# A change to a kernel

A Trainium2 kernel in Tile for eight cores. Each change is traced through the code before it is run; then its result is given, and at the end why.

## The inputs

From the reference program:

~~~python
kernel_name = 'mk_adj_preln_d2_adj_r2_20bb8a'
~~~

The reference program's inputs, by name, type and shape, before any split over the cores:

~~~text
x: bfloat16 [8, 1024, 128]
adj: bfloat16 [1024, 1024]
L0_gnn_Ws: bfloat16 [3, 128, 128]
L0_gnn_bias: bfloat16 [128]
L1_gnn_weight_1: bfloat16 [128, 128, 7]
~~~

## The kernel

This version passes the check below.

~~~python
from concourse import bass, mybir
from concourse.libnrt import (
    TRN2_NUM_CORES_PER_NODE as NODE,
    PhysicalAddress,
    get_dma_mask_from_physical,
    logical_to_physical_core_id,
)
BF = mybir.dt.bfloat16
F32 = mybir.dt.float32
ALU = mybir.AluOpType
ACTF = mybir.ActivationFunctionType
ENG = mybir.EngineType
P = 128
EPS = 1e-5
FLT_MIN = 1.1754944e-38
def input_shard_spec():
    return {"x": (("core_a", "core_b", "hbm"), None, None), "adj": ("hbm", None)}
def kernel(tc, ins, outs):
    nc = tc.nc
    out = outs[0]
    x_in, adj = ins["x"], ins["adj"]
    w0_in, bias_in, w1_in = ins["L0_gnn_Ws"], ins["L0_gnn_bias"], ins["L1_gnn_weight_1"]
    with (
        tc.sbuf_pool(name="sb", bufs=1) as sb,
        tc.psum_pool(name="mmp", bufs=1) as pp,
    ):
        def ps_mm(shape=(P, 512), dt=F32):
            return pp.tile(list(shape), dt, name="mm", tag="mm", bufs=5)
        def ps_tr(shape=(P, 512), dt=F32):
            return pp.tile(list(shape), dt, name="tr", tag="tr", bufs=3)
        x = sb.tile([P, 2, 4, P], BF, name="x")
        x_r = x_in[0].rearrange("(h p c) f -> h p c f", h=2, c=4)
        arow = [sb.tile([P, 1024], BF, name=f"arow{c}") for c in range(4)]
        adj_r = adj.rearrange("(p c) n -> p c n", c=4)
        bias = sb.tile([P, P], BF, name="bias")
        w0 = sb.tile([P, 3, P], BF, name="w0")
        w12 = w0[:, 1:3, :]
        w1 = sb.tile([P, P, 7], BF, name="w1")
        nc.sync.dma_start(out=x[:, 0], in_=x_r[0])
        nc.scalar.dma_start(out=x[:, 1], in_=x_r[1])
        nc.sync.dma_start(out=arow[0][:], in_=adj_r[:, 0, :])
        nc.scalar.dma_start(out=arow[1][:], in_=adj_r[:, 1, :])
        nc.sync.dma_start(out=arow[2][:], in_=adj_r[:, 2, :])
        nc.scalar.preload_act_table(ACTF.Sqrt)
        nc.sync.dma_start(out=bias[:], in_=bias_in.rearrange("(a f) -> a f", a=1).broadcast_to([P, P]))
        nc.sync.dma_start(out=arow[3][:], in_=adj_r[:, 3, :])
        nc.sync.dma_start(out=w0[:], in_=w0_in.rearrange("k f o -> f k o"))
        half_a = nc.scalar.partition_id() % 2
        half_v = nc.vector.partition_id() % 2
        half_g = nc.gpsimd.partition_id() % 2
        ident = sb.tile([P, P], BF, name="ident")
        nc.vector.memset(ident[:], 0.0)
        nc.gpsimd.affine_select(out=ident[:], in_=ident[:], compare_op=ALU.not_equal, fill=1.0,
                                base=0, pattern=[[-1, P]], channel_multiplier=1)
        center = sb.tile([P, P], BF, name="center")
        nc.vector.memset(center[:], -1.0 / P)
        nc.gpsimd.affine_select(out=center[:], in_=center[:], compare_op=ALU.not_equal, fill=1.0 - 1.0 / P,
                                base=0, pattern=[[-1, P]], channel_multiplier=1)
        offd = sb.tile([P, P], BF, name="offd")
        nc.vector.memset(offd[:], 1.0)
        nc.gpsimd.affine_select(out=offd[:], in_=offd[:], compare_op=ALU.not_equal, fill=0.0,
                                base=0, pattern=[[-1, P]], channel_multiplier=1)
        epst = sb.tile([P, 1], F32, name="epst")
        nc.vector.memset(epst[:], EPS)
        ones = sb.tile([P, 1], BF, name="ones")
        nc.vector.memset(ones[:], 1.0)
        warm = sb.tile([P, 512], BF, name="warm")
        nc.vector.memset(warm[:], 0.0)
        def warm_mm(n):
            wps = ps_tr()
            for _ in range(n):
                nc.tensor.matmul(wps[:], lhsT=warm[:, 0:P], rhs=warm[:], start=True, stop=True)
        warm_mm(4)
        at = [sb.tile([P, 8, P], BF, name=f"at{k}") for k in range(8)]
        dm = [sb.tile([P, P], BF, name=f"dm{k}") for k in range(8)]
        gdp = [sb.tile([P, 2, 2, P], BF, name=f"gd{q}") for q in range(4)]
        gd = [gdp[k // 2][:, k % 2] for k in range(8)]
        dd = [sb.tile([P, 2], F32, name=f"dd{q}") for q in range(4)]
        dsc = sb.tile([P, 3, 8], F32, name="dsc")
        dtmp = sb.tile([P, 2, 4], F32, name="dtmp")
        base = [sb.tile([P, 4, P], F32, name=f"base{s}") for s in range(2)]
        x1 = [sb.tile([P, 2, P], F32, name=f"x1{q}") for q in range(4)]
        h0T = sb.tile([P, 8, P], BF, name="h0T")
        xT = sb.tile([P, 8, P], BF, name="xT")
        xb = sb.tile([P, 2, 4, P], F32, name="xb")
        h1T = [sb.tile([P, 2, P], BF, name=f"h1T{q}") for q in range(4)]
        u, cc_, t_, s_ = ([sb.tile([P, 2, P], BF, name=f"{n}{q}") for q in range(4)] for n in "ucts")
        gat = [sb.tile([P, 8, 2, P], BF, name=f"gat{q}") for q in range(4)]
        def blk(m, n, masked):
            if m == n and masked:
                return dm[m][:]
            return at[m][:, (n % 4) + (0 if m // 4 == n // 4 else 4), :]
        class Norm:
            def __init__(self, src, n, tag):
                self.src, self.n = src, n
                self.st = sb.tile([P, n, 6], F32, name=f"st{tag}")
                self.mv = sb.tile([P, n, 2], F32, name=f"mv{tag}")
                self.rs = sb.tile([P, n], F32, name=f"rs{tag}")
                self.nm = sb.tile([P, n], F32, name=f"nm{tag}")
                self.z = sb.tile([P, n, P], BF, name=f"z{tag}")
            def stats(self, c0, c1):
                for c in range(c0, c1):
                    nc.vector.bn_stats(out=self.st[:, c, :], in_=self.src(c))
            def aggr(self):
                for c in range(self.n):
                    nc.vector.bn_aggr(out=self.mv[:, c, :], in_=self.st[:, c, :])
                nc.scalar.activation(out=self.rs[:], in_=self.mv[:, :, 1], func=ACTF.Sqrt, bias=epst[:])
            def scale(self, step):
                if step == 0:
                    nc.vector.reciprocal(self.rs[:], self.rs[:])
                else:
                    nc.vector.scalar_tensor_tensor(out=self.nm[:], in0=self.mv[:, :, 0], scalar=-1.0, in1=self.rs[:],
                                                   op0=ALU.mult, op1=ALU.mult)
            def norm(self, cs, eng):
                for c in cs:
                    if eng == "s":
                        nc.scalar.activation(out=self.z[:, c, :], in_=self.src(c), func=ACTF.Identity,
                                             scale=self.rs[:, c:c + 1], bias=self.nm[:, c:c + 1])
                    else:
                        e = nc.vector if eng == "v" else nc.gpsimd
                        e.tensor_scalar(out=self.z[:, c, :], in0=self.src(c), scalar1=self.rs[:, c:c + 1],
                                        scalar2=self.nm[:, c:c + 1], op0=ALU.mult, op1=ALU.add)
            def transpose(self, tr):
                for c in range(self.n):
                    nc.tensor.transpose(tr[:, c, :], self.z[:, c, :], ident[:])
        shared = [at[k][:] for k in range(4, 8)] + [dd[2][:], dd[3][:]] + [gat[q][:] for q in range(4)]
        with tc.collective(replica_groups=[list(range(8))], shared_outs=shared, sems=14) as cc, tc.manual_schedule():
            def transpose_rows(c):
                tr = ps_mm((P, 8, P), BF)
                src = arow[c][:].rearrange("p (h n j) -> p h j n", h=2, j=4)
                for k in range(8):
                    nc.tensor.transpose(tr[:, k, :], src[:, k // 4, k % 4, :], ident[:])
                return tr
            def evac_rows(c, tr, eng):
                for side in range(2):
                    h = half_v if eng == "v" else half_a
                    off = h * 4 if side == 0 else 4 - h * 4
                    copy = nc.vector.tensor_copy if eng == "v" else nc.scalar.copy
                    copy(at[c][:, 4 * side:4 * side + 4, :], tr[:, bass.ds(off, 4), :])
            def mask_own(c, eng):
                eng.tensor_tensor(out=dm[c][:], in0=at[c][:, c, :], in1=offd[:], op=ALU.mult)
            def send_rows():
                for arm in tc.SwitchCoreId([ENG.Pool], n=NODE):
                    pa = PhysicalAddress.from_phys(arm.pa.phys ^ 1)
                    msgs = [(at[4 + c], at[c], c) for c in range(4)]
                    msgs.insert(3, (dd[2], dd[0], 4))
                    msgs.append((dd[3], dd[1], 5))
                    for dst, src, i in msgs:
                        cc.remote_dma(dst[:], src[:], remote_sem=cc.sems[i], pid=pa.pnc, routing_id=pa.rid,
                                      dma_engine_mask=0xFFFF)
            def recv_rows(c):
                cc.wait_inc(cc.sems[c], 16, acquire=[at[4 + c][:]])
            def mask_rows(c):
                nc.vector.tensor_tensor(out=dm[4 + c][:], in0=at[4 + c][:, c, :], in1=offd[:], op=ALU.mult)
            def deg_mm(kp):
                deg = ps_tr((P, 2), F32)
                for cl in range(2):
                    k = 2 * kp + cl
                    order = [n for n in range(8) if n != k] + [k]
                    for i, n in enumerate(order):
                        nc.tensor.matmul(deg[:, cl:cl + 1], lhsT=blk(k, n, True), rhs=ones[:], start=(i == 0), stop=(i == 7))
                return deg
            def deg_safe(kp, deg):
                b = dtmp[:, 1, 2 * kp:2 * kp + 2]
                nc.vector.tensor_scalar(out=b, in0=deg[:], scalar1=FLT_MIN, scalar2=None, op0=ALU.max)
                nc.scalar.activation(out=b, in_=b, func=ACTF.Sqrt)
            def deg_scale(kp, deg):
                b = dtmp[:, 1, 2 * kp:2 * kp + 2]
                nc.vector.reciprocal(b, b)
                nc.vector.scalar_tensor_tensor(out=dd[kp][:], in0=deg[:], scalar=0.0, in1=b, op0=ALU.is_gt, op1=ALU.mult)
            def with_rstd(kp):
                cs = slice(2 * kp, 2 * kp + 2)
                nc.vector.tensor_tensor(out=dsc[:, 0, cs], in0=dd[kp][:], in1=rstd[:, cs], op=ALU.mult)
            def deg_late(kp):
                cs = slice(2 * kp, 2 * kp + 2)
                nc.vector.tensor_scalar(out=dsc[:, 1, cs], in0=dd[kp][:], scalar1=-1.0, scalar2=None, op0=ALU.mult)
                nc.vector.scalar_tensor_tensor(out=dsc[:, 2, cs], in0=dd[kp][:], scalar=-2.0, in1=dd[kp][:], op0=ALU.mult, op1=ALU.mult)
            def products(kp):
                cw = ps_mm((P, 2, 2, P))
                for cl in range(2):
                    k = 2 * kp + cl
                    nc.tensor.matmul(cw[:, cl].rearrange("p a f -> p (a f)"), lhsT=h0T[:, k, :],
                                     rhs=w12.rearrange("p k o -> p (k o)"), start=True, stop=True)
                return cw
            def scale_products(kp, cw, eng):
                cs = slice(2 * kp, 2 * kp + 2)
                if eng == "v":
                    nc.vector.tensor_tensor(out=gdp[kp][:].rearrange("p c a f -> p c (a f)"), in0=cw[:].rearrange("p c a f -> p c (a f)"),
                                            in1=dsc[:, 0, cs].rearrange("p (c f) -> p c f", f=1).broadcast_to([P, 2, 2 * P]), op=ALU.mult)
                    return
                for cl in range(2):
                    k = 2 * kp + cl
                    if eng[cl] == "s":
                        nc.scalar.activation(out=gd[k], in_=cw[:, cl], func=ACTF.Copy, scale=dsc[:, 0, k:k + 1])
            def base_mm(s):
                pb = ps_tr()
                for c in range(4):
                    nc.tensor.matmul(pb[:, c * P:(c + 1) * P], lhsT=h0T[:, 4 * s + c, :], rhs=w0d[:], start=(c == 0), stop=(c == 3),
                                     skip_group_check=True)
                return pb
            def base_scale(s, pb):
                for c in range(4):
                    k = 4 * s + c
                    nc.scalar.activation(out=base[s][:, c, :], in_=pb[:, c * P:(c + 1) * P], func=ACTF.Copy, scale=rstd[:, k:k + 1])
            def base_add(s):
                nc.vector.tensor_tensor(out=base[s][:], in0=base[s][:], in1=xb[:, s], op=ALU.add)
            class Stage:
                def __init__(self, vec, masked, pre=None):
                    self.vec, self.masked, self.pre = vec, masked, pre
                    self.acc = [None] * 4
                    self.left = [8 + (pre is not None)] * 8
                def _mm(self, m, lhsT, rhs):
                    q = m // 2
                    first = self.acc[q] is None
                    if first:
                        self.acc[q] = ps_mm((P, 2, P))
                    self.left[m] -= 1
                    nc.tensor.matmul(self.acc[q][:, m % 2], lhsT=lhsT, rhs=rhs, start=first, stop=(self.left[m] == 0),
                                     skip_group_check=True)
                def run(self, ms, ns):
                    for n in ns:
                        for m in ms:
                            self._mm(m, blk(m, n, self.masked), self.vec(n))
                def add_pre(self, ms):
                    for m in ms:
                        self._mm(m, h1T[m // 2][:, m % 2, :], self.pre)
            w0d = sb.tile([P, P], BF, name="w0d")
            v = sb.tile([P, 4, P], BF, name="v")
            utmp = [sb.tile([P, 2, P], F32, name=f"utmp{q}") for q in range(4)]
            st0 = sb.tile([P, 8, 6], F32, name="st0")
            mv0 = sb.tile([P, 8, 2], F32, name="mv0")
            rstd = sb.tile([P, 8], F32, name="rstd")
            def stats0(h):
                for c in range(4):
                    nc.vector.bn_stats(out=st0[:, 4 * h + c, :], in_=x[:, h, c, :])
            def xb_half(s):
                off = half_g if s == 0 else 1 - half_g
                nc.gpsimd.tensor_tensor(out=xb[:, s:s + 1], in0=x[:, bass.ds(off, 1)],
                                        in1=bias[:].rearrange("p (a b f) -> p a b f", a=1, b=1).broadcast_to([P, 1, 4, P]), op=ALU.add)
            def center_mm(s):
                pc = ps_tr()
                nc.tensor.matmul(pc[:], lhsT=center[:], rhs=xT[:, 4 * s:4 * s + 4].rearrange("p c n -> p (c n)"), start=True, stop=True)
                return pc
            def center_relu(s, pc):
                nc.scalar.activation(out=h0T[:, 4 * s:4 * s + 4].rearrange("p c n -> p (c n)"), in_=pc[:], func=ACTF.Relu)
            def aggr0(ks):
                for k in ks:
                    nc.vector.bn_aggr(out=mv0[:, k, :], in_=st0[:, k, :])
            sd0 = sb.tile([P, 8], F32, name="sd0")
            xps = ps_tr((P, 8, P), BF)
            for k in range(8):
                nc.tensor.transpose(xps[:, k, :], x[:, k // 4, k % 4, :], ident[:])
            stats0(0)
            nc.vector.tensor_copy(xT[:, 0:4], xps[:, bass.ds(half_v * 4, 4)])
            nc.scalar.copy(xT[:, 4:8], xps[:, bass.ds(4 - half_a * 4, 4)])
            stats0(1)
            aggr0(range(4))
            tr0 = transpose_rows(0)
            pc0 = center_mm(0)
            evac_rows(0, tr0, "s")
            center_relu(0, pc0)
            tr1 = transpose_rows(1)
            pc1 = center_mm(1)
            evac_rows(1, tr1, "v")
            mask_own(0, nc.vector)
            mask_own(1, nc.vector)
            tr2 = transpose_rows(2)
            evac_rows(2, tr2, "s")
            center_relu(1, pc1)
            aggr0(range(4, 8))
            tr3 = transpose_rows(3)
            d0 = deg_mm(0)
            evac_rows(3, tr3, "v")
            deg_safe(0, d0)
            mask_own(2, nc.vector)
            mask_own(3, nc.vector)
            nc.scalar.activation(out=sd0[:], in_=mv0[:, :, 1], func=ACTF.Sqrt, bias=epst[:])
            deg_scale(0, d0)
            for s in range(2):
                off = half_v * 4 if s == 0 else 4 - half_v * 4
                nc.vector.reciprocal(rstd[:, 4 * s:4 * s + 4], sd0[:, bass.ds(off, 4)])
            with_rstd(0)
            cw0, cw1 = products(0), products(1)
            d1 = deg_mm(1)
            warm_mm(1)
            scale_products(0, cw0, "s-")
            deg_safe(1, d1)
            scale_products(0, cw0, "-s")
            cw2 = products(2)
            nc.vector.tensor_tensor(out=w0d[:], in0=w0[:, 0, :], in1=w0[:, 2, :], op=ALU.subtract)
            G = Stage(lambda n: gd[n][:, 1, :], True)
            G.run([0, 1, 2, 3], [0])
            pb0 = base_mm(0)
            G.run([0, 1, 2, 3], [1])
            deg_scale(1, d1)
            with_rstd(1)
            send_rows()
            for c in range(3):
                recv_rows(c)
            cc.wait_inc(cc.sems[4], 16, acquire=[dd[2][:]])
            recv_rows(3)
            cc.wait_inc(cc.sems[5], 16, acquire=[dd[3][:]])
            nc.gpsimd.memset(w1[:, 0:1, :], 0.0)
            nc.sync.dma_start(out=w1[:], in_=w1_in[:])
            scale_products(1, cw1, "v")
            with_rstd(2)
            cw3 = products(3)
            scale_products(2, cw2, "ss")
            pb1 = base_mm(1)
            G.run([0, 1, 2, 3], [2, 3])
            mask_rows(0)
            mask_rows(1)
            G.run([0, 1, 2, 3], [4, 5])
            with_rstd(3)
            scale_products(3, cw3, "v")
            mask_rows(2)
            mask_rows(3)
            base_scale(0, pb0)
            base_scale(1, pb1)
            for s in range(2):
                xb_half(s)
            base_add(0)
            for k in range(3):
                nc.gpsimd.tensor_tensor(out=v[:, 3 - k, :], in0=w1[:, :, 3 - k], in1=w1[:, :, 6 - k], op=ALU.add)
            nc.gpsimd.tensor_copy(v[:, 0, :], w1[:, :, 0])
            G.run([4, 5], [0, 1, 2, 3, 4, 5])
            G.run([6, 7], [0, 1, 2, 3, 4, 5])
            for kp in range(4):
                deg_late(kp)
            def u_evac(q):
                acc = G.acc[q]
                if q % 2 == 0:
                    for cl in range(2):
                        k = 2 * q + cl
                        nc.vector.scalar_tensor_tensor(out=u[q][:, cl, :], in0=acc[:, cl], scalar=dsc[:, 2, k:k + 1],
                                                       in1=gd[k][:, 0, :], op0=ALU.mult, op1=ALU.add)
                else:
                    for cl in range(2):
                        k = 2 * q + cl
                        nc.scalar.activation(out=utmp[q][:, cl, :], in_=acc[:, cl], func=ACTF.Copy, scale=dsc[:, 2, k:k + 1])
                    eng = nc.gpsimd if q == 1 else nc.vector
                    for cl in range(2):
                        eng.tensor_tensor(out=u[q][:, cl, :], in0=utmp[q][:, cl, :], in1=gd[2 * q + cl][:, 0, :], op=ALU.add)
            for q in range(4):
                G.run([2 * q, 2 * q + 1], [6, 7])
                u_evac(q)
            def pairs(tiles):
                return lambda n: tiles[n // 2][:, n % 2, :]
            U = Stage(pairs(u), True)
            nb = [Norm(lambda c, q=q: x1[q][:, c, :], 2, f"b{q}") for q in range(4)]
            def x1_mm(ms):
                U.run(ms, [0, 1, 2, 4, 3, 5, 6, 7])
            def x1_pair(q, prev=None):
                for cl in range(2):
                    k = 2 * q + cl
                    nc.vector.scalar_tensor_tensor(out=x1[q][:, cl, :], in0=U.acc[q][:, cl], scalar=dsc[:, 1, k:k + 1],
                                                   in1=base[k // 4][:, k % 4, :], op0=ALU.mult, op1=ALU.add)
                if prev is not None:
                    nb[prev].scale(0)
                nb[q].stats(0, 1)
                if prev is not None:
                    nb[prev].scale(1)
                nb[q].stats(1, 2)
            def x1_norm(q):
                nb[q].norm([0], "s")
                nb[q].norm([1], "g")
            def h1_t(q):
                tr = ps_tr((P, 2, P), BF)
                nb[q].transpose(tr)
                nc.scalar.activation(out=h1T[q][:], in_=tr[:], func=ACTF.Relu)
            def hv3(q):
                pc = ps_tr((P, 2, P))
                for cl in range(2):
                    nc.tensor.matmul(pc[:, cl], lhsT=h1T[q][:, cl, :], rhs=v[:, 3, :], start=True, stop=True)
                nc.scalar.copy(cc_[q][:], pc[:])
            C = Stage(pairs(cc_), False, v[:, 2, :])
            everym = range(8)
            base_add(1)
            lo, hi = range(4), range(4, 8)
            x1_mm([0, 1])
            x1_pair(0)
            nb[0].aggr()
            x1_mm([2, 3])
            x1_pair(1, 0)
            x1_norm(0)
            nb[1].aggr()
            x1_mm([4, 5])
            x1_mm([6])
            h1_t(0)
            x1_mm([7])
            x1_pair(2, 1)
            x1_norm(1)
            hv3(0)
            nb[2].aggr()
            h1_t(1)
            x1_pair(3, 2)
            x1_norm(2)
            C.run(lo, [0])
            C.run(hi, [0])
            hv3(1)
            nb[3].aggr()
            C.run(lo, [1])
            C.run(hi, [1])
            h1_t(2)
            nb[3].scale(0)
            nb[3].scale(1)
            x1_norm(3)
            C.run(lo, [2])
            C.run(hi, [2])
            hv3(2)
            C.run(lo, [3])
            h1_t(3)
            C.run(hi, [3])
            C.run(lo, [4])
            hv3(3)
            C.run(hi, [4])
            C.run(everym, [5])
            def copy_pair(dst, acc, q):
                if q % 2 == 0:
                    nc.scalar.copy(dst[:], acc[:])
                else:
                    nc.vector.tensor_copy(dst[:], acc[:])
            for q in range(4):
                C.add_pre([2 * q, 2 * q + 1])
                C.run([2 * q, 2 * q + 1], [6, 7])
                copy_pair(t_[q], C.acc[q], q)
            T = Stage(pairs(t_), False, v[:, 1, :])
            for q in range(4):
                T.add_pre([2 * q, 2 * q + 1])
                T.run([2 * q, 2 * q + 1], range(8))
                copy_pair(s_[q], T.acc[q], q)
            S = Stage(pairs(s_), False, v[:, 0, :])
            o_r = out.rearrange("b n f -> (b n) f")
            def finish(q):
                nc.vector.tensor_tensor(out=gat[q][:, 0], in0=S.acc[q][:], in1=x1[q][:], op=ALU.add)
            for q in range(4):
                S.add_pre([2 * q, 2 * q + 1])
                S.run([2 * q, 2 * q + 1], range(8))
                finish(q)
            for arm in tc.SwitchCoreId([ENG.Pool, ENG.SP, ENG.Activation], n=4 * NODE):
                r = arm.logical % 8
                ph = [logical_to_physical_core_id(arm.logical - r + i, arm.node_id_4, trn_type="TRN2") for i in range(8)]
                pa = PhysicalAddress.from_phys(ph[0])
                masks = [get_dma_mask_from_physical(ph[i], ph[0]) for i in range(1, 8)]
                counts = [bin(m).count("1") for m in masks]
                for q in range(4):
                    side, cols = q // 2, slice((q % 2) * 2 * P, (q % 2) * 2 * P + 2 * P)
                    if r != 0:
                        cc.remote_dma(gat[q][:, r], gat[q][:, 0], remote_sem=cc.sems[6 + 2 * q + r // 4], pid=pa.pnc,
                                      routing_id=pa.rid, dma_engine_mask=masks[r - 1])
                    else:
                        for far, eng in ((0, nc.sync), (1, nc.scalar)):
                            cc.wait_inc(cc.sems[6 + 2 * q + far], sum(counts[3:] if far else counts[:3]),
                                        acquire=[gat[q][:, 4 * far:4 * far + 4]])
                            for g in (2 * far, 2 * far + 1):
                                row = g * 2048 + side * 512
                                step = 512 if side else 1536
                                o = o_r[row:row + step + 512].rearrange("(h p c) f -> p h (c f)", c=4, p=P)
                                nh = (step + 512) // 512
                                eng.dma_start(out=o[:, 0:nh:nh - 1, cols], in_=gat[q][:, 2 * g:2 * g + 2].rearrange("p e c f -> p e (c f)"))
~~~

## The check

Each version is built for the chip and then run in the instruction-level simulator with its race detector on. The run must end, and the outputs must be finite and agree with the reference within bounds. A version can fail by a data race, a semaphore race, a deadlock, NaN or inf, wrong values, a read of memory that it has not written, or a refusal by the build. The simulator fills memory that was never written with NaN and refuses most reads of bytes that still belong to an earlier tile. Tile gives a tile its slot at its first write; tiles of one tag take their slots in the order in which the code first writes them, while other ready work may be reordered; a deadlock over slots is found when the kernel is built.

## Change 1, to the kernel above

~~~diff
--- before.py
+++ after.py
@@ -75,7 +75,7 @@
         dm = [sb.tile([P, P], BF, name=f"dm{k}") for k in range(8)]
         gdp = [sb.tile([P, 2, 2, P], BF, name=f"gd{q}") for q in range(4)]
         gd = [gdp[k // 2][:, k % 2] for k in range(8)]
-        dd = [sb.tile([P, 2], F32, name=f"dd{q}") for q in range(4)]
+        dd = [sb.tile([P, 4], F32, name=f"dd{q}") for q in range(2)]
         dsc = sb.tile([P, 3, 8], F32, name="dsc")
         dtmp = sb.tile([P, 2, 4], F32, name="dtmp")
         base = [sb.tile([P, 4, P], F32, name=f"base{s}") for s in range(2)]
@@ -123,7 +123,7 @@
             def transpose(self, tr):
                 for c in range(self.n):
                     nc.tensor.transpose(tr[:, c, :], self.z[:, c, :], ident[:])
-        shared = [at[k][:] for k in range(4, 8)] + [dd[2][:], dd[3][:]] + [gat[q][:] for q in range(4)]
+        shared = [at[k][:] for k in range(4, 8)] + [dd[1][:]] + [gat[q][:] for q in range(4)]
         with tc.collective(replica_groups=[list(range(8))], shared_outs=shared, sems=14) as cc, tc.manual_schedule():
             def transpose_rows(c):
                 tr = ps_mm((P, 8, P), BF)
@@ -143,8 +143,7 @@
                 for arm in tc.SwitchCoreId([ENG.Pool], n=NODE):
                     pa = PhysicalAddress.from_phys(arm.pa.phys ^ 1)
                     msgs = [(at[4 + c], at[c], c) for c in range(4)]
-                    msgs.insert(3, (dd[2], dd[0], 4))
-                    msgs.append((dd[3], dd[1], 5))
+                    msgs.append((dd[1], dd[0], 4))
                     for dst, src, i in msgs:
                         cc.remote_dma(dst[:], src[:], remote_sem=cc.sems[i], pid=pa.pnc, routing_id=pa.rid,
                                       dma_engine_mask=0xFFFF)
@@ -152,31 +151,26 @@
                 cc.wait_inc(cc.sems[c], 16, acquire=[at[4 + c][:]])
             def mask_rows(c):
                 nc.vector.tensor_tensor(out=dm[4 + c][:], in0=at[4 + c][:, c, :], in1=offd[:], op=ALU.mult)
-            def deg_mm(kp):
-                deg = ps_tr((P, 2), F32)
-                for cl in range(2):
-                    k = 2 * kp + cl
+            def deg_mm(deg, ks):
+                for k in ks:
                     order = [n for n in range(8) if n != k] + [k]
                     for i, n in enumerate(order):
-                        nc.tensor.matmul(deg[:, cl:cl + 1], lhsT=blk(k, n, True), rhs=ones[:], start=(i == 0), stop=(i == 7))
-                return deg
-            def deg_safe(kp, deg):
-                b = dtmp[:, 1, 2 * kp:2 * kp + 2]
-                nc.vector.tensor_scalar(out=b, in0=deg[:], scalar1=FLT_MIN, scalar2=None, op0=ALU.max)
-                nc.scalar.activation(out=b, in_=b, func=ACTF.Sqrt)
-            def deg_scale(kp, deg):
-                b = dtmp[:, 1, 2 * kp:2 * kp + 2]
-                nc.vector.reciprocal(b, b)
-                nc.vector.scalar_tensor_tensor(out=dd[kp][:], in0=deg[:], scalar=0.0, in1=b, op0=ALU.is_gt, op1=ALU.mult)
-            def with_rstd(kp):
-                cs = slice(2 * kp, 2 * kp + 2)
-                nc.vector.tensor_tensor(out=dsc[:, 0, cs], in0=dd[kp][:], in1=rstd[:, cs], op=ALU.mult)
-            def deg_late(kp):
-                cs = slice(2 * kp, 2 * kp + 2)
-                nc.vector.tensor_scalar(out=dsc[:, 1, cs], in0=dd[kp][:], scalar1=-1.0, scalar2=None, op0=ALU.mult)
-                nc.vector.scalar_tensor_tensor(out=dsc[:, 2, cs], in0=dd[kp][:], scalar=-2.0, in1=dd[kp][:], op0=ALU.mult, op1=ALU.mult)
-            def products(kp):
-                cw = ps_mm((P, 2, 2, P))
+                        nc.tensor.matmul(deg[:, k:k + 1], lhsT=blk(k, n, True), rhs=ones[:], start=(k == 0 and i == 0),
+                                         stop=(i == 7), skip_group_check=True)
+            def deg_scale(deg):
+                safe, pos = dtmp[:, 0], dtmp[:, 1]
+                nc.vector.tensor_scalar(out=safe, in0=deg[:], scalar1=FLT_MIN, scalar2=None, op0=ALU.max)
+                nc.scalar.activation(out=safe, in_=safe, func=ACTF.Sqrt)
+                nc.vector.scalar_tensor_tensor(out=pos, in0=deg[:], scalar=0.0, in1=rstd[:, 0:4], op0=ALU.is_gt, op1=ALU.mult)
+                nc.vector.reciprocal(safe, safe)
+                nc.vector.tensor_tensor(out=dsc[:, 0, 0:4], in0=pos, in1=safe, op=ALU.mult)
+                nc.vector.scalar_tensor_tensor(out=dd[0][:], in0=deg[:], scalar=0.0, in1=safe, op0=ALU.is_gt, op1=ALU.mult)
+            def deg_late(s):
+                cs = slice(4 * s, 4 * s + 4)
+                nc.vector.tensor_scalar(out=dsc[:, 1, cs], in0=dd[s][:], scalar1=-1.0, scalar2=None, op0=ALU.mult)
+                nc.vector.scalar_tensor_tensor(out=dsc[:, 2, cs], in0=dd[s][:], scalar=-2.0, in1=dd[s][:], op0=ALU.mult, op1=ALU.mult)
+            def products(kp, ps):
+                cw = ps((P, 2, 2, P))
                 for cl in range(2):
                     k = 2 * kp + cl
                     nc.tensor.matmul(cw[:, cl].rearrange("p a f -> p (a f)"), lhsT=h0T[:, k, :],
@@ -266,55 +260,41 @@
             mask_own(1, nc.vector)
             tr2 = transpose_rows(2)
             evac_rows(2, tr2, "s")
+            nc.scalar.activation(out=sd0[:], in_=mv0[:, :, 1], func=ACTF.Sqrt, bias=epst[:])
             center_relu(1, pc1)
+            tr3 = transpose_rows(3)
             aggr0(range(4, 8))
-            tr3 = transpose_rows(3)
-            d0 = deg_mm(0)
             evac_rows(3, tr3, "v")
-            deg_safe(0, d0)
             mask_own(2, nc.vector)
             mask_own(3, nc.vector)
-            nc.scalar.activation(out=sd0[:], in_=mv0[:, :, 1], func=ACTF.Sqrt, bias=epst[:])
-            deg_scale(0, d0)
+            deg = ps_tr((P, 4), F32)
+            deg_mm(deg, [0, 1])
+            cw0 = products(0, ps_mm)
+            deg_mm(deg, [2, 3])
+            cw1, cw2, cw3 = products(1, ps_mm), products(2, ps_mm), products(3, ps_tr)
             for s in range(2):
                 off = half_v * 4 if s == 0 else 4 - half_v * 4
                 nc.vector.reciprocal(rstd[:, 4 * s:4 * s + 4], sd0[:, bass.ds(off, 4)])
-            with_rstd(0)
-            cw0, cw1 = products(0), products(1)
-            d1 = deg_mm(1)
-            warm_mm(1)
-            scale_products(0, cw0, "s-")
-            deg_safe(1, d1)
-            scale_products(0, cw0, "-s")
-            cw2 = products(2)
+            deg_scale(deg)
+            scale_products(0, cw0, "ss")
+            scale_products(1, cw1, "v")
             nc.vector.tensor_tensor(out=w0d[:], in0=w0[:, 0, :], in1=w0[:, 2, :], op=ALU.subtract)
+            pb0 = base_mm(0)
             G = Stage(lambda n: gd[n][:, 1, :], True)
-            G.run([0, 1, 2, 3], [0])
-            pb0 = base_mm(0)
-            G.run([0, 1, 2, 3], [1])
-            deg_scale(1, d1)
-            with_rstd(1)
+            G.run([0, 1, 2, 3], [0, 1, 2, 3])
             send_rows()
-            for c in range(3):
+            for c in range(4):
                 recv_rows(c)
-            cc.wait_inc(cc.sems[4], 16, acquire=[dd[2][:]])
-            recv_rows(3)
-            cc.wait_inc(cc.sems[5], 16, acquire=[dd[3][:]])
+            cc.wait_inc(cc.sems[4], 16, acquire=[dd[1][:]])
             nc.gpsimd.memset(w1[:, 0:1, :], 0.0)
             nc.sync.dma_start(out=w1[:], in_=w1_in[:])
-            scale_products(1, cw1, "v")
-            with_rstd(2)
-            cw3 = products(3)
+            nc.vector.tensor_tensor(out=dsc[:, 0, 4:8], in0=dd[1][:], in1=rstd[:, 4:8], op=ALU.mult)
             scale_products(2, cw2, "ss")
+            scale_products(3, cw3, "v")
             pb1 = base_mm(1)
-            G.run([0, 1, 2, 3], [2, 3])
-            mask_rows(0)
-            mask_rows(1)
             G.run([0, 1, 2, 3], [4, 5])
-            with_rstd(3)
-            scale_products(3, cw3, "v")
-            mask_rows(2)
-            mask_rows(3)
+            for c in range(4):
+                mask_rows(c)
             base_scale(0, pb0)
             base_scale(1, pb1)
             for s in range(2):
@@ -325,8 +305,8 @@
             nc.gpsimd.tensor_copy(v[:, 0, :], w1[:, :, 0])
             G.run([4, 5], [0, 1, 2, 3, 4, 5])
             G.run([6, 7], [0, 1, 2, 3, 4, 5])
-            for kp in range(4):
-                deg_late(kp)
+            for s in range(2):
+                deg_late(s)
             def u_evac(q):
                 acc = G.acc[q]
                 if q % 2 == 0:
~~~

### Trace

1. The diff, hunk by hunk.
 - `dd`: four [P,2] F32 tiles become two [P,4] tiles.
 - `shared`: lists `dd[1]` instead of `dd[2]`, `dd[3]`.
 - `send_rows`: one `dd` message on `cc.sems[4]`; `sems[5]` loses its sender.
 - Helpers: `deg_mm(deg, ks)` fills four columns of one `tr` tile; `deg_safe` and `with_rstd` go; `deg_scale`, `deg_late`, `products(kp, ps)` change.
 - Main body: the `sd0` activation moves up; `aggr0(range(4, 8))` now follows `tr3`; one `deg` tile; `cw3` moves to tag `tr`; `warm_mm(1)` goes; G runs, waits, scales and masks are regrouped.
 - Tail: `deg_late` runs over two halves.

2. Names. Does anything still use `dd[2]`, `dd[3]`, `with_rstd` or `deg_safe`? The receive now acquires `dd[1][:]`, the scale for 4:8 reads `dd[1][:]`, and `deg_late(s)` reads `dd[s]` for s = 0, 1. The calls to the deleted helpers are deleted too. `scale_products(0, cw0, "ss")` takes the scalar branch for cl = 0 and 1, writing `gd[0]` and `gd[1]`. Names are closed.

3. Remote message. `dd[0][:]` to `dd[1][:]` is [P,4] F32, 16 bytes a partition on both sides. The mask is 0xFFFF and the wait is `cc.wait_inc(cc.sems[4], 16, ...)`, one sender to one wait. `sems[5]` has neither sender nor wait left. Sems 6 to 13 serve the gather, so nothing collides.

4. The degree tile. `deg` is [P,4] in one bank. k = 0, i = 0 has `start=True` and clears the bank's bits; columns 1, 2, 3 then start with clear bits, so their first matmul overwrites and the next seven add. The Trainium skill's page on PSUM gives this idiom: `first_mm` only on the first matmul in the bank, with disjoint columns. The products between `deg_mm(deg, [0, 1])` and `deg_mm(deg, [2, 3])` go to other tiles, hence other banks, so they cannot clear these bits. Sums are intact.

5. Operands of `deg_mm`. k = 0 reads `at[0]` blocks and `dm[0]`; k = 3 reads `at[3]` and `dm[3]`. `evac_rows(3, tr3, "v")` and `mask_own(2)`, `mask_own(3)` precede the calls. Written before read.

6. Slots of tag `mm`, five. tr0 to tr3 take 0 to 3, cw0 takes 4, cw1 takes 0 once tr0 is evacuated, cw2 takes 1, G.acc[0] takes 2, G.acc[1] takes 3. G.acc[2] needs cw0's slot, freed by `scale_products(0, cw0, "ss")`; G.acc[3] needs cw1's, freed by `scale_products(1, cw1, "v")`. Both stand before `G.run([4, 5], ...)`. No cycle here.

7. Slots of tag `tr`, three. warm 0, xps 1, pc0 2, pc1 0, deg 1 after both xT copies, cw3 2 after `center_relu(0, pc0)`, pb0 0 after `center_relu(1, pc1)`. pb1 needs deg's slot; deg's last reader is the final line of `deg_scale`, which waits only for the deg matmuls, `rstd` and the Sqrt. cw3 is [P,2,2,128] F32, 2048 bytes, one bank. `scale_products(3, cw3, "v")` depends on `dd[1]` from the peer; that send needs `dd[0]` and `at[0..3]`, not cw3. No deadlock shows.

8. `deg_scale`. `safe` and `pos` are [P,4] slices of `dtmp` [P,2,4]. `safe` is written by the max, then Sqrt, then reciprocal; `pos` is written from `deg` and `rstd[:, 0:4]`. Each vector instruction has at most one PSUM tensor input (`deg`), which respects the rule that a second PSUM input reads as zeros. `dsc[:, 0, 0:4]` is complete before `scale_products(0, ...)`. Legal, given a good `rstd`.

9. So who makes `rstd`? It is the reciprocal of `sd0[:, bass.ds(off, 4)]`, for both halves, so all eight columns of `sd0` are used. `sd0` comes from `nc.scalar.activation(out=sd0[:], in_=mv0[:, :, 1], func=ACTF.Sqrt, bias=epst[:])`, which reads eight values a partition. Does every one of the eight have a writer ahead of it?

10. Writers of `mv0` in the new order: `aggr0(range(4))` writes k = 0 to 3 after `stats0(1)`. Then come tr0, pc0, `evac_rows(0, ...)`, `center_relu(0, pc0)`, tr1, pc1, `evac_rows(1, ...)`, `mask_own(0)`, `mask_own(1)`, tr2, `evac_rows(2, tr2, "s")`. The `sd0` activation is next. Only after it come `center_relu(1, pc1)`, `tr3 = transpose_rows(3)` and `aggr0(range(4, 8))`. Before the change `aggr0(range(4, 8))` stood well ahead of the activation; now it stands behind it.

11. Could dependency tracking restore the order? The tracker follows the order of the code. The activation is traced as a reader before the second `aggr0` is traced as a writer, so their relation is write-after-read: the four `bn_aggr` instructions wait for the activation, not the reverse. No earlier line writes `mv0[:, 4:8, :]`; `mv0` is a `bufs=1` tile of its own name with no memset. The read therefore meets four never-written words per partition on every core and every schedule.

12. What follows. Those bytes hold the NaN fill, so `sd0[:, 4:8]` would be NaN. With half 0, `rstd[:, 4:8]` takes them; with half 1, offset 4 puts them in `rstd[:, 0:4]`, which feeds `pos`, `dsc` and `gd` directly. Either way they would reach the products. The later `aggr0` does not repair `sd0`, which is computed once.

13. Remaining places. `mask_rows(c)` for c = 0 to 3 stands after `recv_rows`, and `dm[4..7]` is first read in `G.run([4, 5], ...)`, after it. `G.run([0, 1, 2, 3], [4, 5])` reads the own rows `at[0..3]` and `gd[4]`, `gd[5]`, written by `scale_products(2, cw2, "ss")`. `base_mm(0)` follows the `w0d` subtract. `deg_late(1)` reads `dd[1]` after its acquire. These places show no second fault.

14. Weighing. Slots, semaphores and bits hold up. The certain fault is the `sd0` activation reading `mv0[:, 4:8, 1]` before `aggr0(range(4, 8))`; it is early and independent of timing. The forecast is a first failure at that read of unwritten memory, with NaN as its consequence if the run continues.

Verdict before the run: it reads memory that it has not written, or goes out of bounds (chance of passing: 3 in 100).

### Result

The version read memory that it had not written, or went out of bounds.

~~~text
concourse.bass_interp.WorkerFailure: Worker process crashed during simulation: 1 (exit code 1), 2 (exit code 1), 3 (exit code 1), 4 (exit code 1), 5 (exit code 1), 6 (exit code 1), 7 (exit code 1), 8 (exit code 1)
Worker 1 raised RuntimeError: Attempt to read data for sbuf tensor mv0_216 (id: 82) accessed memory that's partially uninitialized
(The other workers' errors are in this exception's `raised`, and on stderr.)
~~~

## Trying a fix

Step 10 found this fault: `mv0_216` is the tile `mv0`, partly uninitialized in columns 4 to 7 when the moved `sd0` activation reads it, on all 8 workers. A repair must put `aggr0(range(4, 8))` ahead of that read; moving the activation restores the order without touching the regrouping.

~~~diff
--- before.py
+++ after.py
@@ -261,8 +261,8 @@
             tr2 = transpose_rows(2)
             evac_rows(2, tr2, "s")
-            nc.scalar.activation(out=sd0[:], in_=mv0[:, :, 1], func=ACTF.Sqrt, bias=epst[:])
             center_relu(1, pc1)
             tr3 = transpose_rows(3)
             aggr0(range(4, 8))
+            nc.scalar.activation(out=sd0[:], in_=mv0[:, :, 1], func=ACTF.Sqrt, bias=epst[:])
             evac_rows(3, tr3, "v")
             mask_own(2, nc.vector)
~~~

All eight `bn_aggr` writes now precede the `sd0` read, and `rstd` is still taken after it. The early crash hid everything behind it: the shared `deg` bank, the move of `cw3` to tag `tr`, and the single `dd` message. Slots come free before reuse in both tags, the bits keep the four sums apart, and one sender serves one wait, so a second fault is unlikely. Chance of passing: 92 in 100.

The patched version passed the check.

The run confirms that no uninitialized read is left and that the regrouped program passes in the simulator; it was not run on a chip. The patch cures the fault, giving up the activation's place ahead of `center_relu(1, pc1)`; `aggr0(range(4, 8))` could instead move ahead of the activation.

## Why change 1 failed

The deciding rule is that the code's order fixes which access depends on which: a writer traced after a reader is made to wait for it and cannot feed it. It comes from the way Tile tracks dependencies. Before the change the activation stood after `mask_own(3, nc.vector)`, with `aggr0(range(4, 8))` ahead of `tr3`, and that order protected the read. A chip would be harmed too (not run): `sd0` would be computed from leftover bytes.

The trace in hindsight. The forecast was right. Steps 9 to 11 decided it, and they hold. Step 12's route to `rstd` also recounts correctly: offset 4 puts the bad half in `rstd[:, 4:8]` for half 0 and in `rstd[:, 0:4]` for half 1. The patched version's pass bears out, for the simulator, what steps 3 to 8 conclude on slots, semaphores and the shared degree bank, though no run tested any of these hunks alone.

To carry over. When a read of a tile is moved earlier or a write to it later, list the tile's writers and check that every part the read covers has the writer of the value it needs ahead of it in the code, since a writer traced later is only made to wait for the read.
